# A change to a kernel

A Trainium2 kernel in raw Bass. Each change is traced through the code before it is run; then its result is given, and at the end why.

## The inputs

From the reference program:

~~~python
kernel_name = 'mk_audio_tower_d1_tok_audfeat256_r4_3b5fea'
~~~

The reference program's inputs, by name, type and shape:

~~~text
x: float32 [4, 750, 128]
L0_tok_kernel: float32 [3, 128, 64]
L0_tok_bias: float32 [64]
L0_tok_beta: float32 [64]
L0_tok_moving_mean: float32 [64]
L0_tok_moving_var: float32 [64]
L0_attn_Wqkv: float32 [64, 1536]
L0_attn_bqkv: float32 [1536]
L0_attn_W0: float32 [512, 64]
L0_attn_b0: float32 [64]
L0_ffn_w1s: float32 [255, 64]
L0_ffn_b1s: float32 [255]
L0_ffn_w2s: float32 [255, 64, 64]
L0_ffn_b2s: float32 [255, 64]
~~~

## The kernel

This version passes the check below. Parts that the changes do not touch are left out, as marked.

~~~python
from contextlib import ExitStack
import numpy as np
import concourse.bass as bass
from concourse import mybir
B, NIN, CIN = 4, 750, 128
TAPS, D = 3, 64
N = NIN - TAPS + 1
H = 8
NPAIR = H // 2
DEPTH = 8
NODES = 2 ** DEPTH - 1
LEAVES = 2 ** (DEPTH - 1)
P = 128
NT = -(-N // P)
START = [min(t * P, N - P) for t in range(NT)]
DUP = NT * P - N
# ... lines 17 to 22 stand in the diff
TT = B * NT
XP = 125
XB = NIN // XP
T = B * N
LN_GROUPS = (((0, 0), (0, 1), (0, 2), (1, 1), (1, 2), (1, 3)), ((0, 3), (0, 4), (0, 5), (1, 0), (1, 4), (1, 5)),
# ... lines 28 to 30 left out
PAD = 752
XW = T + 2
LN_GROUPS = (((0, 0), (0, 1), (0, 2), (1, 1), (1, 2), (1, 3)), ((0, 3), (0, 4), (0, 5), (1, 0), (1, 4), (1, 5)),
# ... lines 34 to 41 left out
C_ONE, C_W, C_H, C_ID = D, D + 1, D + 1 + DEPTH, 2 * D + 1 + DEPTH
RW = C_ID + 1
# ... lines 44 to 49 left out
def tower(nc, x, k_tok, bias, beta, mean, var, Wqkv, bqkv, W0, b0, w1s, b1s, w2s, b2s, rows, hbuf, out):
# ... lines 51 to 54 left out
    X = mybir.AxisListType.X
    ctx = ExitStack()
    with ctx:
        def sb(name, shape, dt=f32):
            return ctx.enter_context(nc.sbuf_tensor(name, shape, dt))
        def sem(name):
            return ctx.enter_context(nc.semaphore(name))
# ... lines 62 to 69 left out
        xhT = sb("xhT", [P, XW], f16)
        wq = sb("wq", [P, 2, 2 * H * D + H * D], f16)
        q32 = sb("q32", [P, 2, PAD])
        k32 = sb("k32", [P, 2, PAD])
        qk = sb("qk", [P, 3, PAD])
        va = sb("va", [P, 8 * PAD])
        xrow = sb("xrow", [P, TT, RW])
        xT2 = sb("xT2", [D + 1, NT * P])
        lm = sb("lm", [P, 2, NT, 256])
        L, M = lm[:, 0], lm[:, 1]
        ML = sb("ML", [P, NT, 256])
        gt = sb("gt", [P, NT, LEAVES])
        m7 = sb("m7", [P, TT, LEAVES], bf16)
        run = sb("run", [P, NT + 1, LEAVES], bf16)
        xin = lm[0:XP].rearrange("p a t n -> p (a t n)")[:, 0:B * XB * CIN].rearrange(
            "p (j c) -> p j c", c=CIN)
        xT = ML[:].rearrange("p t n -> p (t n)")[:, 0:B * NIN // 2].bitcast(bf16).rearrange("p (r n) -> p r n", r=B)
# ... lines 87 to 93 stand in the diff
        hn = m7[:].rearrange("p t n -> p (t n)").bitcast(f32).rearrange("p (b t d) -> p b t d", b=B, t=NT)
# ... lines 95 to 111 left out
        cb = sb("cb", [35, H * D], f16)
        pick = sb("pick", [35, 3, P], f16)
        w1n = sb("w1n", [P, 2, D])
        w1T = sb("w1T", [D + 1, 256])
        idf = sb("idf", [P, P])
        idb = sb("idb", [P, P], bf16)
        idh = sb("idh", [P, P], f16)
        tri = sb("tri", [P, P], bf16)
        tri_i = sb("tri_i", [P, P], bf16)
        ones = sb("ones", [P, P], bf16)
        sel = sb("sel", [P, 2])
        valid = sb("valid", [P, NT])
# ... lines 124 to 130 stand in the diff
        rank = sb("rank", [P, TT])
        leaf = sb("leaf", [P, TT])
# ... lines 133 to 152 left out
        yv = va[:, z0 + 2 * DEPTH * D:z0 + 4 * DEPTH * D].rearrange("p (r c) -> p r c", r=2)
        xsT = qk[:].rearrange("p j n -> p (j n)")[:, 0:3 * 512].rearrange("p (r c) -> p r c", r=3)
# ... lines 155 to 160 stand in the diff
        def banks(k):
            return k + 3 * max(0, k - ST_TILES)
        (s_par, s_w, s_bq, s_w0, s_w1, s_b1, s_tab, s_low, s_fill, s_id, s_segs, s_sego) = [
            sem(n) for n in ("params_in", "wqkv_in", "bq_in", "w0_in", "w1_in",
                             "b1_in", "table_in", "low_table_in", "rows_filled", "consts_ready", "own_slots_written",
                             "overflow_written")]
        (s_sgn, s_xtp, s_xtc, s_cv, s_h, s_hn, s_sum, s_rs, s_xn, s_hi, s_xhl, s_xhp, s_xhT, s_wh, s_wq, s_bnb, s_kq,
# ... lines 168 to 175 stand in the diff
        s_xin = [sem(f"x_in{b}") for b in range(B)]
        s_xsr = [sem(f"rows_in{r}") for r in range(NX)]
        s_outr = [sem(f"out_written{r}") for r in range(NO)]
        s_st = [sem(f"stacks_in{r}") for r in range(3)]
        (s_dd, s_ex, s_at, s_wyv, s_hy, s_h2, s_c2, s_ss2, s_xh2, s_ml, s_lg, s_m7, s_rk, s_gelu) = [sem(n) for n in (
            "diag_shifted", "diag_exp", "at_ready", "av_weighted", "av_added", "h2_sums", "ln2_squares", "ln2_sumsq",
            "xhat2_ready", "masked_logits", "path_logits", "leaf_masks", "ranks", "gelu_done")]
# ... lines 183 to 185 left out
        (s_b0, s_bnp, s_bn, s_bq8, s_z7, s_zl, s_xp, s_xc, s_y, s_yv, s_wy, s_sl, s_yo) = [sem(n) for n in (
            "b0_in", "bn_by_feature", "bn_ready", "q_bias_ready", "w7_zeros", "low_zeros", "xs_T", "xsT_copied", "y_ready", "y_moved", "weighted", "levels_summed", "rows_out")]
        vs, ps_, as_ = sem("vector_step"), sem("pool_step"), sem("scalar_step")
        def chain(engine, s):
            n = [0]
            def link(ins):
                n[0] += 1
                ins.then_inc(s, 1)
                engine.wait_ge(s, n[0])
# ... lines 195 to 240 stand in the diff
        freed.update({f: (s_fd, n + 1) for n, f in enumerate(by_dve)})
# ... lines 242 to 254 stand in the diff
            link(ops.tensor_scalar(gt[:, :, 0:LEAVES - 1], L[:, :, 0:LEAVES - 1], 0.0, None, ALU.is_gt))
            for lv in range(DEPTH - 1):
                n = 2 ** lv
                par_ = M[:, :, n - 1:2 * n - 1]
                kid = M[:, :, 2 * n - 1:4 * n - 1].rearrange("p t (n c) -> p t n c", c=2)
                link(ops.tensor_tensor(kid[:, :, :, 1], par_, gt[:, :, n - 1:2 * n - 1], ALU.mult))
                link(ops.tensor_tensor(kid[:, :, :, 0], par_, kid[:, :, :, 1], ALU.subtract))
        def leaf_masks(b, eng, ops, link):
            if b >= 1:
                eng.wait_ge(s_lg, b)
            ops.tensor_tensor(ML[:, :, 0:NODES], M[:, :, 0:NODES], L[:, :, 0:NODES], ALU.mult).then_inc(s_ml, 1)
            t0 = b * NT
            link(ops.tensor_tensor(m7[:, t0:t0 + NT, :], M[:, :, LEAVES - 1:NODES],
                                   valid[:].unsqueeze(2).to_broadcast([P, NT, LEAVES]), ALU.mult))
            if b >= 1:
                link(ops.tensor_tensor(run[:, 0, :], run[:, NT, :], ones[:], ALU.mult))
            for j in range(NT):
                link(ops.tensor_tensor(run[:, j + 1, :], run[:, j, :], m7[:, t0 + j, :], ALU.add))
            eng.sem_inc(s_m7, 1)
        block = ctx.enter_context(nc.Block())
        @block.sync
        def _(sp):
# ... lines 277 to 303 left out
            def h_in(b, groups):
# ... lines 305 to 307 left out
                for t in range(NT):
                    m = min(HALF, CLASS_N[CLASSES[t // 2]] - HALF * (t % 2))
                    r0 = b * N + TOKEN0[t]
                    sp.dma_start(xrow[0:m, b * NT + t, C_H:C_ID], hbuf[r0:r0 + 3 * m - 2:3, :]).then_inc(s_hr[b], 16)
            wv = w2s.rearrange("n d o -> d n o")
# ... lines 313 to 319 stand in the diff
                        sp.wait_ge(s_lo, 2 * w + 1)
                    dst = slice(half_ * D, (half_ + 1) * D)
# ... lines 322 to 341 left out
                if w == 5:
                    sp.dma_start(rows.rearrange("(t p) c -> p t c", p=P),
                                 zrow[:].unsqueeze(1).to_broadcast([P, F_TILES, RW])).then_inc(s_fill, 16)
                if w == 7:
                    sp.dma_start(w7[0:D, :].rearrange("p (n o) -> p n o", o=D),
                                 wv[:, LEAVES - 1:, :]).then_inc(s_tab, 16)
# ... lines 348 to 354 stand in the diff
                if src is bv:
                    sp.wait_ge(s_zl, 1)
                for e0, lvs in LOW:
                    m = 2 ** lvs[-1]
                    dst = tv[rows_, e0:e0 + m * len(lvs), :].rearrange("p (m s) o -> p m s o", s=len(lvs))
# ... lines 360 to 385 left out
        def _(pool):
# ... lines 387 to 471 left out
            def qk_prod(w):
# ... lines 473 to 476 left out
                gp.tensor_tensor(qk[:, w % 3, 0:N], q32[:, w % 2, 0:N], k32[:, w % 2, 0:N],
                                 ALU.mult).then_inc(s_prod, 1)
            def qk_lo(w):
# ... lines 480 to 495 stand in the diff
                link(gp.tensor_scalar(ln2[:, 2, :], ln2[:, 0, :], -1.0 / D, 0.0, ALU.mult, ALU.add))
                link(gp.tensor_tensor(cent[:, 0], xrow[:, bt, C_H:C_ID],
                                      ln2[:, 2, :].unsqueeze(2).to_broadcast([P, NT, D]), ALU.add))
                gp.tensor_tensor(sq[:], cent[:, 0], cent[:, 0], ALU.mult).then_inc(s_c2, 1)
            def ln2_rstd(b):
                pool.wait_ge(s_ss2, b + 1)
                link(gp.tensor_scalar(ln2[:, 2, :], ln2[:, 1, :], 1.0 / D, LN_EPS, ALU.mult, ALU.add))
                link(gp.tensor_tensor(ln2[:, 3, :], ln2[:, 2, :], half[:, 0:NT], ALU.pow))
# ... lines 504 to 511 left out
            def own_slots(b):
                if b == 0:
                    pool.wait_ge(s_fill, 16)
                pool.wait_ge(s_slot, b + 1)
                for t in range(b * NT, (b + 1) * NT):
                    scatter(t, slot, s_segs)
# ... lines 518 to 529 left out
            for u in range(NU + NPAIR):
                b, ph = u // NPAIR - 1, u % NPAIR
# ... lines 532 to 534 left out
                if u + AHEAD < NU:
# ... lines 536 to 564 stand in the diff
            link(gp.memset(xsT[D:P], 0.0))
            pool.sem_inc(s_zl, 1)
# ... lines 567 to 570 left out
            FIRST = 6
# ... lines 572 to 589 left out
        def _(pe):
# ... lines 591 to 598 stand in the diff
                xp = z[:, 0:384].bitcast(bf16).rearrange("p (j n) -> p j n", j=XB)
                for j in range(XB):
                    last = nc.tensor.transpose(xp[:, j, 0:XP], sgn[:, b * XB + j, :], idb[0:XP, 0:XP])
# ... lines 602 to 621 left out
            for n in range(2):
                last = mm(Z[3][:, 512 + n * D:512 + (n + 1) * D], bnp[:, n:n + 1].to_broadcast([D, P]), idf[0:D, 0:D],
                          start=True, stop=True)
# ... lines 625 to 651 stand in the diff
                    last = nc.tensor.transpose(z[0:D, h * D:(h + 1) * D], wst[0:D, g * H * D + h:(g + 1) * H * D:H],
                                               idf[0:D, 0:D])
                last.then_inc(s_full, 1)
            def v_times_w0(g):
# ... lines 656 to 658 left out
                for h in range(H):
                    last = mm(z[:, h * D:(h + 1) * D], wvT[:, h].rearrange("p a c -> p (a c)"), w0n[:, h, :],
                              start=True, stop=True)
                last.then_inc(s_full, 1)
            def v_bias_w0():
                z = take(("cb", 0))
                pe.wait_ge(s_bq, 32)
# ... lines 666 to 683 stand in the diff
                    last = mm(zt, pick[:, g, 0:XP], cb[:, js], start=False, stop=True)
                last.then_inc(s_full, 1)
            def w1_T():
                z = take(("w1", 0))
                pe.wait_ge(s_w1, 32)
# ... lines 689 to 734 stand in the diff
                    xhat_T(f[1], take(f)).then_inc(s_full, 1)
                elif kind == "cv":
                    conv(f[1], take(f)).then_inc(s_full, 1)
# ... lines 738 to 742 left out
                    v_bias_w0()
# ... lines 744 to 764 stand in the diff
                    if u < NU:
                        scores(u, i)
# ... lines 767 to 773 stand in the diff
            mm(U[:, 128:256], og[:].to_broadcast([P, P]), tri[:], start=True, stop=True)
            mm(U[:, 256:257], tri_i[:], og[:], start=True, stop=True).then_inc(s_pre, 1)
# ... lines 776 to 853 left out
        def _(act):
# ... lines 855 to 874 left out
            def xhat_copy(b, z):
                xp = z[:, 0:384].bitcast(f16)
                j = 0
                while j < NT:
                    xb, t = LN_GROUPS[b][j]
# ... lines 880 to 883 left out
                    c1 = min(c0 + n * P, START[-1]) if t < NT - 1 else N
# ... lines 885 to 907 stand in the diff
                act.wait_ge(*freed["cb", 0])
                act.wait_ge(s_id, 2)
                sc_.copy(cb[0:3, :], c32[:, 0, :]).then_inc(s_ch, 1)
            def v_bias_low():
                act.wait_ge(s_cl, 1)
# ... lines 913 to 927 stand in the diff
                elif kind == "wt":
                    if f[1]:
                        act.wait_ge(*full(("wm", f[1] - 1)))
                    sc_.copy(wvT, z[0:D, 0:H * D].rearrange("p (h c) -> p h c", h=H).unsqueeze(2).to_broadcast(
                        [D, H, 2, D])).then_inc(s_fa, 1)
                elif kind == "w1":
                    act.wait_ge(s_id, 2)
# ... lines 935 to 959 stand in the diff
                sc_.copy(mw[:, 0, g * H * D:(g + 1) * H * D], zone(("wm", g))[:, 0:H * D]).then_inc(s_mhi, 1)
            act.wait_ge(s_xtp, 1)
            x_copy(0, Z[0]).then_inc(s_xtc, 1)
# ... lines 963 to 968 left out
            w_hi(2)
# ... lines 970 to 979 stand in the diff
            take(("xh", 1))
            x_hi(2)
            for u in range(NU + NPAIR):
                for i in range(2 * NT):
                    if u < NU:
# ... lines 985 to 997 stand in the diff
            def path_weights(m):
# ... lines 999 to 1023 left out
        def _(dve):
# ... lines 1025 to 1034 left out
            def center(b, z):
# ... lines 1036 to 1049 left out
                link(v.tensor_tensor(sq[:], c, c, ALU.mult))
                link(v.tensor_reduce(l[:, 1, :], sq[:], X, ALU.add))
# ... lines 1052 to 1058 stand in the diff
            def normalise(b):
                l = ln1[:, b % 2]
# ... lines 1061 to 1086 left out
            center(2, zone(("cv", 2)))
# ... lines 1088 to 1122 stand in the diff
                dve.wait_ge(s_mhi, g + 1)
# ... lines 1124 to 1136 stand in the diff
                dve.wait_ge(s_rk, b + 1)
                static_slots(b)
            def take(f):
                kind = f[0]
                if kind == "cv":
                    center(f[1], zone(f))
                elif kind == "wm":
# ... lines 1144 to 1155 stand in the diff
                dve.wait_ge(s_c2, b + 1)
                v.tensor_reduce(ln2[:, 1, :], sq[:], X, ALU.add).then_inc(s_ss2, 1)
            def ln2_last():
                bt = slice((B - 1) * NT, TT)
# ... lines 1160 to 1179 left out
            def path_logits(b):
                dve.wait_ge(s_ml, b + 1)
                for lv in range(DEPTH):
                    n = 2 ** lv
                    last = v.tensor_reduce(lg[:, b * NT:(b + 1) * NT, lv], ML[:, :, n - 1:2 * n - 1], X, ALU.add)
                last.then_inc(s_lg, 1)
                dve.wait_ge(s_lg, b + 1)
            for u in range(NU + NPAIR):
                b, ph = u // NPAIR - 1, u % NPAIR
                for i in range(2 * NT):
                    if u < NU:
# ... lines 1191 to 1218 stand in the diff
            link(v.tensor_scalar(ogi[:, 1:2], ogi[:, 0:1], 5, None, ALU.arith_shift_right))
# ... lines 1220 to 1283 left out
def kernel(**inputs):
# ... lines 1285 to 1289 left out
    for name in _INS:
        a = np.ascontiguousarray(inputs[name])
        arrays[f"in_{name}"] = a
        args.append(nc.dram_tensor(f"in_{name}", a.shape, _mybir.dt.from_np(a.dtype), kind="ExternalInput").ap())
# ... lines 1294 to 1299 left out
~~~

## The check

Each version is built for the chip and then run in the instruction-level simulator with its race detector on. The run must end, and the outputs must be finite and agree with the reference within bounds. A version can fail by a data race, a semaphore race, a deadlock, NaN or inf, wrong values, a read of memory that it has not written, or a refusal by the build. The simulator fills memory that was never written with NaN and refuses most reads of bytes that still belong to an earlier tile.

## Change 1, to the kernel above

~~~diff
--- before.py
+++ after.py
@@ -17,6 +17,8 @@
 CLASSES = (1, 2, 0)
 CLASS_N = {0: 250, 1: 249, 2: 249}
 CLASS_AT = {1: 0, 2: 249, 0: 498}
+PSUM_AT = {1: 0, 2: 249, 0: 512}
+PARTS = {1: (1, 2), 2: (0,)}
 HALF = 125
 KST = [CLASS_AT[c] + HALF * h for c in CLASSES for h in range(2)]
 TOKEN0 = [3 * HALF * h + c for c in CLASSES for h in range(2)]
@@ -87,7 +89,7 @@
         o_mw, o_pr, o_wv, o_end = 3 * H * D, 6 * H * D, 6 * H * D + 2 * NT * P, 8 * H * D + 2 * NT * P
         wst = va[:, 0:o_mw]
         mw = va[:, o_mw:o_pr].bitcast(f16).rearrange("p (a n) -> p a n", a=2)
-        prod = va[:, o_pr:o_wv].rearrange("p (r t a o) -> p r t a o", r=2, t=NT, a=2)
+        prod = va[:, o_pr:o_wv].rearrange("p (r n) -> p r n", r=2)
         wvT = va[0:D, o_wv:o_end].rearrange("p (h a c) -> p h a c", h=H, a=2)
         sgn = qk[0:XP].rearrange("p j n -> p (j n)")[:, 0:B * XB * CIN // 2].bitcast(bf16).rearrange(
             "p (j c) -> p j c", c=CIN)
@@ -124,7 +126,7 @@
         dup_out = sb("dup_out", [P, NT])
         nm = sb("nm", [P, 4, 2 * NT])
         sm = sb("sm", [P, 4, 2 * NT])
-        at = sb("at", [P, 4, 2 * NT])
+        at = sb("at", [P, 8, 2 * NT])
         ln1 = sb("ln1", [P, 2, 4, NT])
         ln2 = sb("ln2", [P, 4, NT])
         lg = sb("lg", [P, TT, DEPTH])
@@ -155,6 +157,7 @@
         NO = 12
         yo = lm[:].rearrange("p a t n -> p (a t n)")[:, 0:NO * D].rearrange("p (r c) -> p r c", r=NO)
         Z = [ctx.enter_context(nc.psum_tensor(f"Z{i}", [P, 1024], f32)) for i in range(4)]
+        E = [Z[3][:, 0:512], Z[3][:, 512:1024]]
         NY = 6
         def y_bank(n):
             return Z[1 + n // 2 % 3][:, 512 * (n % 2):512 * (n % 2) + 512]
@@ -168,8 +171,8 @@
          s_hb) = [sem(n) for n in (
             "signs", "x_blocks_T", "x_blocks_copied", "conv_done", "bn_scaled", "h_ready", "ln_sums", "ln_rstd", "ln_x",
             "x_hi", "x_lo", "xhat_T", "xhat_copied", "wq_hi", "wq_split", "bn_rows", "kq_ready", "h_plus_b0")]
-        (s_full, s_fa, s_fd, s_max, s_qc, s_kc, s_lo, s_prod, s_mhi, s_ch, s_cl, s_cb) = [sem(n) for n in (
-            "psum_filled", "psum_freed_by_act", "psum_freed_by_dve", "maxima", "qk_hi_q", "qk_hi_k", "qk_lo", "qk_prod",
+        (s_full, s_fa, s_fd, s_score, s_exp, s_first, s_pf, s_max, s_qc, s_kc, s_lo, s_prod, s_mhi, s_ch, s_cl, s_cb) = [sem(n) for n in (
+            "bank_filled", "bank_freed_by_act", "bank_freed_by_dve", "scores", "exps", "first_qk_out", "first_qk", "maxima", "qk_hi_q", "qk_hi_k", "qk_lo", "qk_prod",
             "vw0_hi", "bias_row_hi", "bias_row_lo", "bias_rows")]
         s_hw = [sem(f"h_rows_written{g}") for g in range(B)]
         s_hr = [sem(f"h_rows_in{b}") for b in range(B)]
@@ -195,46 +198,50 @@
             return link
         NU = B * NPAIR
         AHEAD = 2
-        FIRST = [("q", 0), ("k", 0), ("q", 1), ("k", 1), ("xb", 2), ("xb", 3), ("xh", 1), ("cv", 2)]
+        LASTB = NU - NPAIR
+        FIRST = [("xb", 2), ("xb", 3), ("xh", 1), ("cv", 2)]
         def fills(u, i):
             b, ph = u // NPAIR - 1, u % NPAIR
             f = []
-            if 1 <= u <= NU and i == 0:
-                f.append(("d", u - 1))
-            if u + AHEAD < NU and i in (1, 3):
-                f.append(("qk"[i // 2], u + AHEAD))
-            f += {(0, 4): [("xh", 2)], (0, 5): [("cv", 3)], (0, 7): [("wt", 0)], (0, 9): [("wm", 0)],
-                  (0, 11): [("wt", 1)], (1, 2): [("wm", 1)], (1, 4): [("xh", 3)], (1, 5): [("wt", 2)],
-                  (1, 7): [("wm", 2)], (1, 9): [("cb", 0)], (1, 11): [("w1", 0)], (2, 5): [("y", 0)],
-                  (2, 9): [("y", 1)]}.get((u, i), [])
-            if 3 <= u <= NU and i == 5:
-                f.append(("y", u - 1))
-            if b >= 0 and ph == 2:
-                f += {5: [("t", b)], 8: [("l", b, 0)], 10: [("l", b, 1)]}.get(i, [])
-            if b >= 1 and (ph == 3 if b < B - 1 else ph == 1) and i == 7:
-                f.append(("r", b - 1))
-            if b == B - 1 and ph == 3 and i == 11:
-                f.append(("r", b))
+            if 1 <= u <= NU and i < 3:
+                f.append(("d", u - 1, i))
+            if u + AHEAD < NU and 3 <= i <= 6:
+                f.append(("q" if i < 5 else "k", u + AHEAD, 2 - i % 2))
+            f += {(0, 1): [("wt", 0)], (0, 7): [("wm", 0)], (0, 8): [("xh", 2)], (0, 9): [("cv", 3)],
+                  (0, 11): [("wt", 1)], (1, 7): [("wm", 1)], (1, 8): [("xh", 3)], (1, 9): [("wt", 2)],
+                  (1, 11): [("wm", 2)], (2, 7): [("cb", 0)], (2, 9): [("w1", 0)]}.get((u, i), [])
+            if 0 <= b < B - 1 and ph < 2 and i in (7, 9, 11):
+                f.append(("yt", b, 3 * ph + (i - 7) // 2))
+            if LASTB < u <= NU and i in (7, 9):
+                f.append(("yp", u - 1, (i - 7) // 2))
+            if 0 <= b < B - 1 and ph == 3:
+                f += {7: [("t", b, 0)], 8: [("t", b, 1)], 9: [("l", b, 0)], 10: [("l", b, 1)], 11: [("l", b, 2)]}.get(i, [])
+            if 1 <= b and ph == 2 and i in (7, 9):
+                f.append(("r", b - 1, (i - 7) // 2))
+            if b == B - 1 and ph == 1:
+                f += {7: [("t", b, 0)], 8: [("t", b, 1)], 9: [("l", b, 0)], 10: [("l", b, 1)], 11: [("l", b, 2)]}.get(i, [])
+            if b == B - 1 and ph == 3 and i in (7, 9):
+                f.append(("r", b, (i - 7) // 2))
             return f
+        def whole(f):
+            return f if f[0] != "d" else f[:2]
+        def jobs(u, i):
+            return [whole(f) for f in fills(u, i) if f[0] != "d" or f[2] == 2]
         BY_ACT = ("q", "k", "xb", "xh", "wt", "cb", "w1", "t", "l")
         def act_takes(u, i):
             u, i = (u, i + 1) if i < 2 * NT - 1 else (u + 1, 0)
-            return [f for f in fills(u, i) if f[0] in BY_ACT]
+            return [f for f in jobs(u, i) if f[0] in BY_ACT]
         def dve_takes(u, i):
             u, i = (u, i - 1) if i else (u - 1, 2 * NT - 1)
-            return [f for f in fills(u, i) if f[0] not in BY_ACT] if u >= 0 else []
+            return [f for f in jobs(u, i) if f[0] not in BY_ACT] if u >= 0 else []
         STEPS = [(u, i) for u in range(NU + NPAIR) for i in range(2 * NT)]
         order, freed = list(FIRST), {}
         by_act = [f for f in FIRST if f[0] in BY_ACT]
         by_dve = [f for f in FIRST if f[0] not in BY_ACT]
         for u, i in STEPS:
-            if u < NU:
-                order.append(("s", u, i))
-                by_act.append(("s", u, i))
-            order += fills(u, i)
+            order += jobs(u, i)
             by_act += act_takes(u, i)
             by_dve += dve_takes(u, i)
-        by_dve.append(("r", B - 1))
         number = {f: n for n, f in enumerate(order)}
         assert sorted(by_act + by_dve, key=str) == sorted(order, key=str)
         freed.update({f: (s_fa, n + 1) for n, f in enumerate(by_act)})
@@ -242,13 +249,15 @@
         def full(f):
             return s_full, number[f] + 1
         def zone(f):
-            return Z[(number[f] + 3) % 4]
+            return E[number[f] % 2]
+        def evacuated(kind, w):
+            return freed[kind, w, 2] if w >= 2 else (s_first, 2 * w + "qk".index(kind) + 1)
         def xhat_ready(n):
             return freed["xh", n - 1] if n > 1 else (s_xhT, 1)
         def v_tile(b, t):
             return divmod(2 * T + b * N + TOKEN0[t], 3)
         def path_masks(b, eng, ops, link):
-            eng.wait_ge(*freed["l", b, 1])
+            eng.wait_ge(*freed["l", b, 2])
             if b >= 1:
                 eng.wait_ge(s_rk, b)
             link(ops.memset(M[:, :, 0:1], 1.0))
@@ -313,7 +322,7 @@
             for w in range(NU):
                 r, c = w % 3, w % 2
                 if w >= 3:
-                    sp.wait_ge(*full(("s", w - 3, 2 * NT - 1)))
+                    sp.wait_ge(s_score, 2 * NT * (w - 2))
                 sp.wait_ge(s_qc, w + 1)
                 for half_ in range(2):
                     if half_:
@@ -348,7 +357,7 @@
                     sp.wait_ge(s_z7, 1)
                     sp.dma_start(w7[D:D + 1, :].rearrange("p (n o) -> p n o", o=D),
                                  b2s[LEAVES - 1:, :].unsqueeze(0)).then_inc(s_tab, 16)
-            sp.wait_ge(*full(("s", NU - 1, 2 * NT - 1)))
+            sp.wait_ge(s_score, 2 * NT * NU)
             tv = wlow.rearrange("p (e o) -> p e o", o=D)
             bv = b2s.unsqueeze(0)
             for rows_, src in ((slice(0, D), wv), (slice(D, D + 1), bv)):
@@ -480,16 +489,25 @@
                 part_lo("q", w)
                 part_lo("k", w)
                 qk_prod(w)
-            def add_heads(w):
-                b = w // NPAIR
-                pool.wait_ge(s_wyv, w + 1)
-                if w % NPAIR == 0:
+            def add_heads(b, t):
+                k = NT * b + t
+                pool.wait_ge(s_wyv, k + 1)
+                if t == 0:
                     pool.wait_ge(s_hb, b + 1)
-                hv = xrow[0:XP, b * NT:(b + 1) * NT, C_H:C_ID]
-                pw = prod[0:XP, w % 2]
+                hv = xrow[0:XP, k, C_H:C_ID]
+                pw = prod[0:XP, k % 2, 0:8 * D]
+                for n in (4 * D, 2 * D, D):
+                    link(gp.tensor_tensor(pw[:, 0:n], pw[:, 0:n], pw[:, n:2 * n], ALU.add))
+                gp.tensor_tensor(hv, hv, pw[:, 0:D], ALU.add).then_inc(s_hy, 1)
+            def add_pair(w):
+                pool.wait_ge(s_wyv, NT * (B - 1) + 2 * (w - LASTB) + 2)
+                if w == LASTB:
+                    pool.wait_ge(s_hb, B)
+                hv = xrow[0:XP, TT - NT:TT, C_H:C_ID]
+                pw = prod[0:XP, w % 2].rearrange("p (t a o) -> p t a o", t=NT, a=2)
                 link(gp.tensor_tensor(hv, hv, pw[:, :, 0, :], ALU.add))
                 gp.tensor_tensor(hv, hv, pw[:, :, 1, :], ALU.add).then_inc(s_hy, 1)
-                pool.wait_ge(s_hy, w + 1)
+                pool.wait_ge(s_hy, NT * (B - 1) + w - LASTB + 1)
             def ln2_squares(b):
                 pool.wait_ge(s_h2, b + 1)
                 bt = slice(b * NT, (b + 1) * NT)
@@ -536,29 +554,30 @@
                     qk_lo(u + AHEAD)
                 if u == 1:
                     token_numbers()
-                if u == 2:
+                if u == 3:
                     h_bias(0)
                     h_bias(1)
                     h_bias(2)
                     h_bias(3)
-                    add_heads(0)
-                    add_heads(1)
-                if 3 <= u < NU:
-                    add_heads(u - 1)
-                if 0 <= b < B - 1 and ph == 3:
-                    path_masks(b, pool, gp, link)
-                if 1 <= b and ph == 0:
-                    leaf_masks(b - 1, pool, gp, link)
-                if b >= 2 and ph == 0:
-                    own_slots(b - 2)
-                if 0 <= b < B - 1 and ph == 1:
+                if 0 <= b < B - 1 and ph < 2:
+                    for t in range(3 * ph, 3 * ph + 3):
+                        add_heads(b, t)
+                if LASTB < u < NU:
+                    add_pair(u - 1)
+                if 0 <= b < B - 1 and ph == 2:
                     ln2_squares(b)
                     ln2_rstd(b)
                     ln2_x(b)
-                if b == B - 1 and ph == 1:
-                    ln2_rstd(b)
+                if 1 <= b and ph == 0:
+                    path_masks(b - 1, pool, gp, link)
+                if 1 <= b and ph == 1:
+                    leaf_masks(b - 1, pool, gp, link)
+                if b >= 2 and ph == 3:
+                    own_slots(b - 2)
+                if u == NU:
+                    ln2_rstd(B - 1)
                     pool.sem_inc(s_rs2, 1)
-            pool.wait_ge(*full(("s", NU - 1, 2 * NT - 1)))
+            pool.wait_ge(s_score, 2 * NT * NU)
             link(gp.memset(wlow[D:P, :], 0.0))
             pool.sem_inc(s_zl, 1)
             pool.wait_ge(*full(("d", NU - 1)))
@@ -591,8 +610,8 @@
             mm = nc.tensor.matmul
             pe.wait_ge(s_id, 1)
             def take(f):
-                if number[f] >= 4:
-                    pe.wait_ge(*freed[order[number[f] - 4]])
+                if number[f] >= 2:
+                    pe.wait_ge(*freed[order[number[f] - 2]])
                 return zone(f)
             def x_blocks(b, z):
                 pe.wait_ge(s_sgn, b + 1)
@@ -625,27 +644,27 @@
             last.then_inc(s_bnb, 1)
             conv(1, Z[1][:, 512:1024]).then_inc(s_cv, 1)
             xhat_T(0, Z[2]).then_inc(s_xhp, 1)
-            def project(kind, w):
+            def project(kind, w, part, z):
                 b, j = divmod(w, NPAIR)
-                z = take((kind, w))
                 pe.wait_ge(*xhat_ready(GROUPS_FOR[kind][b]))
                 base = "qkv".index(kind) * T + b * N
-                for c in CLASSES:
+                for c in PARTS[part]:
                     r0, g = divmod(base + c, 3)
-                    at0, n = CLASS_AT[c], CLASS_N[c]
-                    cuts = [(at0, 512), (512, at0 + n)] if at0 < 512 < at0 + n else [(at0, at0 + n)]
                     for a in range(2):
-                        for e0, e1 in cuts:
-                            last = mm(z[:, e0:e1], wq[:, a, g * H * D + j * P:g * H * D + (j + 1) * P],
-                                      xhT[:, r0 + e0 - at0:r0 + e1 - at0], start=(a == 0), stop=(a == 1))
-                last.then_inc(s_full, 1)
-            def diagonal(w):
-                z = take(("d", w))
-                pe.wait_ge(s_prod, w + 1)
-                for t in range(NT):
+                        last = mm(z[:, PSUM_AT[c] % 512:PSUM_AT[c] % 512 + CLASS_N[c]],
+                                  wq[:, a, g * H * D + j * P:g * H * D + (j + 1) * P],
+                                  xhT[:, r0:r0 + CLASS_N[c]], start=(a == 0), stop=(a == 1))
+                return last
+            def diagonal(w, n):
+                if n == 0:
+                    take(("d", w))
+                    pe.wait_ge(s_prod, w + 1)
+                z = zone(("d", w))
+                for t in range(2 * n, 2 * n + 2):
                     last = mm(z[0:XP, t:t + NT + 1:NT], qk[:, w % 3, KST[t]:KST[t] + XP], sel[:],
                               start=True, stop=True)
-                last.then_inc(s_full, 1)
+                if n == 2:
+                    last.then_inc(s_full, 1)
             def v_weights_T(g):
                 z = take(("wt", g))
                 for h in range(H):
@@ -666,18 +685,24 @@
                 for h in range(H):
                     last = mm(z[0:3, h * D:(h + 1) * D], bqn[0:D, :, h], w0n[:, h, :], start=True, stop=True)
                 last.then_inc(s_full, 1)
-            def heads_out(w):
-                b, j = divmod(w, NPAIR)
-                z = take(("y", w))
-                if w == 0:
+            def heads_out(b, t):
+                z = take(("yt", b, t))
+                if b == 0 and t == 0:
                     pe.wait_ge(*freed["wm", 2])
                     pe.wait_ge(s_cb, 1)
                     pe.wait_ge(s_id, 2)
                 pe.wait_ge(*xhat_ready(GROUPS_FOR["v"][b]))
+                r0, g = v_tile(b, t)
+                for a in range(2):
+                    mm(z[0:XP, :], xhT[:, r0:r0 + XP], mw[:, a, g * H * D:(g + 1) * H * D], start=(a == 0), stop=False)
+                mm(z[0:XP, :], pick[:, g, 0:XP], cb[:], start=False, stop=True).then_inc(s_full, 1)
+            def pair_out(w, n):
+                b, j = divmod(w, NPAIR)
+                z = take(("yp", w, n))
                 js = slice(j * P, (j + 1) * P)
-                for t in range(NT):
+                for t in range(4 * n, min(4 * n + 4, NT)):
                     r0, g = v_tile(b, t)
-                    zt = z[0:XP, t * P:(t + 1) * P]
+                    zt = z[0:XP, t % 4 * P:(t % 4 + 1) * P]
                     for a in range(2):
                         mm(zt, xhT[:, r0:r0 + XP], mw[:, a, g * H * D + j * P:g * H * D + (j + 1) * P],
                            start=(a == 0), stop=False)
@@ -689,46 +714,53 @@
                 nc.tensor.transpose(z[0:D, 0:P], w1n[:, 0, :], idf[:])
                 nc.tensor.transpose(z[0:D, P:NODES], w1n[0:NODES - P, 1, :],
                                     idf[0:NODES - P, 0:NODES - P]).then_inc(s_full, 1)
-            def x2_T(b):
-                z = take(("t", b))
+            def x2_T(b, n):
+                z = take(("t", b, n))
                 pe.wait_ge(s_xh2, b + 1)
-                for t in range(NT):
-                    last = nc.tensor.transpose(z[0:D + 1, t * P:(t + 1) * P], xrow[:, b * NT + t, 0:D + 1], idf[:])
+                for t in range(3):
+                    last = nc.tensor.transpose(z[0:D + 1, t * P:(t + 1) * P], xrow[:, b * NT + 3 * n + t, 0:D + 1], idf[:])
                 last.then_inc(s_full, 1)
             def logits(b, n):
                 z = take(("l", b, n))
                 if n == 0:
                     pe.wait_ge(s_b1, 16)
-                    pe.wait_ge(*freed["t", b])
-                for t in range(3):
-                    last = mm(z[:, t * 256:(t + 1) * 256], xT2[:, (3 * n + t) * P:(3 * n + t + 1) * P], w1T[:],
+                    pe.wait_ge(*freed["t", b, 1])
+                for t in range(2):
+                    last = mm(z[:, t * 256:(t + 1) * 256], xT2[:, (2 * n + t) * P:(2 * n + t + 1) * P], w1T[:],
                               start=True, stop=True)
                 last.then_inc(s_full, 1)
-            def ranks(b):
-                z = take(("r", b))
+            def ranks(b, n):
+                z = take(("r", b, n))
                 pe.wait_ge(s_m7, b + 1)
-                for t in range(NT):
-                    mm(z[:, t * P:(t + 1) * P], tri[:], m7[:, b * NT + t, :], start=True, stop=False)
-                    last = mm(z[:, t * P:(t + 1) * P], ones[:], run[:, t, :], start=False, stop=True)
+                for t in range(3):
+                    mm(z[:, t * P:(t + 1) * P], tri[:], m7[:, b * NT + 3 * n + t, :], start=True, stop=False)
+                    last = mm(z[:, t * P:(t + 1) * P], ones[:], run[:, 3 * n + t, :], start=False, stop=True)
                 last.then_inc(s_full, 1)
             def scores(u, i):
                 hd, t = divmod(i, NT)
-                z = take(("s", u, i))
+                n = 2 * NT * u + i
+                z = Z[n % 3]
+                if n >= 3:
+                    pe.wait_ge(s_exp, n - 2)
+                else:
+                    pe.wait_ge(s_first, n + 2)
                 if i == 0:
                     pe.wait_ge(s_st[u % 3], 16 * 8 * (u // 3 + 1))
                 for a in range(2):
                     for c0, c1 in ((0, 512), (512, N)):
                         last = mm(z[0:XP, c0:c1], kst[:, u % 3, a, hd, KST[t]:KST[t] + XP],
                                   qst[:, u % 3, hd, c0:c1], start=(a == 0), stop=(a == 1))
-                last.then_inc(s_full, 1)
+                last.then_inc(s_score, 1)
             def fill(f):
                 kind = f[0]
                 if kind in "qk":
-                    project(*f)
+                    project(*f, take(f)).then_inc(s_full, 1)
                 elif kind == "d":
-                    diagonal(f[1])
-                elif kind == "y":
-                    heads_out(f[1])
+                    diagonal(f[1], f[2])
+                elif kind == "yt":
+                    heads_out(f[1], f[2])
+                elif kind == "yp":
+                    pair_out(f[1], f[2])
                 elif kind == "xb":
                     x_blocks(f[1], take(f)).then_inc(s_full, 1)
                 elif kind == "xh":
@@ -744,21 +776,25 @@
                 elif kind == "w1":
                     w1_T()
                 elif kind == "t":
-                    x2_T(f[1])
+                    x2_T(f[1], f[2])
                 elif kind == "l":
                     logits(f[1], f[2])
                 else:
-                    ranks(f[1])
+                    ranks(f[1], f[2])
+            def first_project(kind, w, z):
+                project(kind, w, 1, z[:, 0:512])
+                project(kind, w, 2, z[:, 512:1024]).then_inc(s_pf, 1)
             pe.wait_ge(s_bn, 1)
             pe.wait_ge(s_wq, 3)
-            project("q", 0)
+            first_project("q", 0, Z[3])
             pe.wait_ge(s_xtc, 2)
-            project("k", 0)
+            first_project("k", 0, Z[0])
             pe.wait_ge(s_h, 2)
-            project("q", 1)
+            first_project("q", 1, Z[1])
             pe.wait_ge(s_xhT, 1)
-            project("k", 1)
-            for f in FIRST[4:]:
+            first_project("k", 1, Z[2])
+            pe.wait_ge(s_first, 1)
+            for f in FIRST:
                 fill(f)
             for u in range(NU + NPAIR):
                 for i in range(2 * NT):
@@ -767,7 +803,7 @@
                     for f in fills(u, i):
                         fill(f)
             pe.wait_ge(s_m7, B)
-            pe.wait_ge(*freed["r", B - 1])
+            pe.wait_ge(*freed["r", B - 1, 1])
             U = Z[3]
             mm(U[:, 0:1], run[:, NT, :], ones[:, 0:1], start=True, stop=True).then_inc(s_cnt, 1)
             pe.wait_ge(s_og, 1)
@@ -885,23 +921,23 @@
                     last = sc_.copy(xhT[:, xb * N + c0:xb * N + c1], xp[:, j * P:j * P + c1 - c0])
                     j += n
                 return last
-            def qk_out(kind, w):
+            def qk_out(kind, w, part, z):
                 b, j = divmod(w, NPAIR)
-                if w == 0:
-                    act.wait_ge(s_bq8, 1)
-                act.wait_ge(*full((kind, w)))
-                if w >= 2:
+                if w >= 2 and part == 1:
                     act.wait_ge(s_prod, w - 1)
-                z = zone((kind, w))
                 dst = {"q": q32, "k": k32}[kind][:, w % 2]
                 base = "qkv".index(kind) * T + b * N
-                for c in CLASSES:
+                for c in PARTS[part]:
                     g = (base + c) % 3
                     bv = (bq8 if kind == "q" else bq)[:, g * NPAIR + j:g * NPAIR + j + 1]
-                    cs = slice(CLASS_AT[c], CLASS_AT[c] + CLASS_N[c])
-                    last = sc_.activation(dst[:, cs], z[:, cs], ACT.Identity, bias=bv,
+                    last = sc_.activation(dst[:, CLASS_AT[c]:CLASS_AT[c] + CLASS_N[c]],
+                                          z[:, PSUM_AT[c] % 512:PSUM_AT[c] % 512 + CLASS_N[c]], ACT.Identity, bias=bv,
                                           scale=D ** -0.5 if kind == "q" else 1.0)
-                last.then_inc(s_fa, 1)
+                return last
+            def first_out(kind, w, z):
+                act.wait_ge(s_pf, 2 * w + "qk".index(kind) + 1)
+                qk_out(kind, w, 1, z[:, 0:512])
+                qk_out(kind, w, 2, z[:, 512:1024]).then_inc(s_first, 1)
             def v_bias_rows():
                 act.wait_ge(*full(("cb", 0)))
                 sc_.copy(c32[:, 0, :], zone(("cb", 0))[0:3, 0:H * D]).then_inc(s_fa, 1)
@@ -913,15 +949,14 @@
                 sc_.copy(cb[32:35, :], c32[:, 1, :]).then_inc(s_cb, 1)
             def take(f):
                 kind = f[0]
-                if kind in "qk":
-                    qk_out(*f)
-                    return
                 if kind == "cb":
                     v_bias_rows()
                     return
                 act.wait_ge(*full(f))
                 z = zone(f)
-                if kind == "xb":
+                if kind in "qk":
+                    qk_out(*f, z).then_inc(s_fa, 1)
+                elif kind == "xb":
                     x_copy(f[1], z).then_inc(s_fa, 1)
                 elif kind == "xh":
                     xhat_copy(f[1], z).then_inc(s_fa, 1)
@@ -935,25 +970,26 @@
                     sc_.mul(w1T[0:D, NODES:256], idf[0:D, 0:1], 0.0)
                     sc_.copy(w1T[0:D, 0:NODES], z[0:D, 0:NODES]).then_inc(s_fa, 1)
                 elif kind == "t":
-                    if f[1]:
-                        act.wait_ge(*full(("l", f[1] - 1, 1)))
-                    sc_.copy(xT2[:], z[0:D + 1, 0:NT * P]).then_inc(s_fa, 1)
+                    _, b, n = f
+                    if b and n == 0:
+                        act.wait_ge(*full(("l", b - 1, 2)))
+                    sc_.copy(xT2[:, 384 * n:384 * n + 384], z[0:D + 1, 0:384]).then_inc(s_fa, 1)
                 else:
                     _, b, n = f
                     if b >= 1 and n == 0:
                         act.wait_ge(s_m7, b)
-                    sc_.copy(L[:, 3 * n:3 * n + 3, :].rearrange("p t n -> p (t n)"), z[:, 0:768]).then_inc(s_fa, 1)
+                    sc_.copy(L[:, 2 * n:2 * n + 2, :].rearrange("p t n -> p (t n)"), z).then_inc(s_fa, 1)
             def exps(u, i):
                 n = 2 * NT * u + i
                 act.wait_ge(s_max, n + 1)
                 if i == 0 and u >= 4:
                     act.wait_ge(s_at, u - 3)
-                z = zone(("s", u, i))[0:XP, 0:N]
+                z = Z[n % 3][0:XP, 0:N]
                 sc_.activation(z, z, ACT.Exp, bias=nm[0:XP, u % 4, i:i + 1],
-                               accum_out=sm[0:XP, u % 4, i:i + 1]).then_inc(s_fa, 1)
+                               accum_out=sm[0:XP, u % 4, i:i + 1]).then_inc(s_exp, 1)
             def diag_exp(w):
                 act.wait_ge(s_dd, w + 1)
-                av = at[0:XP, w % 4]
+                av = at[0:XP, w % 8]
                 sc_.activation(av, av, ACT.Exp).then_inc(s_ex, 1)
             def vw0_hi(g):
                 act.wait_ge(*full(("wm", g)))
@@ -970,10 +1006,11 @@
             x_hi(0)
             act.wait_ge(s_xhp, 1)
             xhat_copy(0, Z[2]).then_inc(s_xhT, 1)
-            take(("q", 0))
-            take(("k", 0))
-            take(("q", 1))
-            take(("k", 1))
+            act.wait_ge(s_bq8, 1)
+            first_out("q", 0, Z[3])
+            first_out("k", 0, Z[0])
+            first_out("q", 1, Z[1])
+            first_out("k", 1, Z[2])
             take(("xb", 2))
             take(("xb", 3))
             x_hi(1)
@@ -985,13 +1022,13 @@
                         exps(u, i)
                     for f in act_takes(u, i):
                         take(f)
-                    if (u, i) in ((0, 9), (1, 2), (1, 7)):
-                        vw0_hi({0: 0, 2: 1, 7: 2}[i] if u else 0)
-                    if (u, i) == (1, 0):
+                    if (u, i) in ((0, 7), (1, 7), (1, 11)):
+                        vw0_hi(u + i // 11)
+                    if (u, i) == (1, 4):
                         x_hi(3)
-                    if (u, i) == (1, 11):
+                    if (u, i) == (2, 9):
                         v_bias_low()
-                    if 1 <= u <= NU and i == 2:
+                    if 1 <= u <= NU and i == 4:
                         diag_exp(u - 1)
             act.wait_ge(s_zl, 2)
             sc_.activation(warm[:], half[0:1, 0:1], ACT.Gelu)
@@ -1052,7 +1089,7 @@
                 v.tensor_scalar(l[:, 2, :], l[:, 1, :], 1.0 / D, LN_EPS, ALU.mult, ALU.add).then_inc(s_sum, 1)
             def hi_cast(kind, w):
                 n = "qk".index(kind)
-                dve.wait_ge(*freed[kind, w])
+                dve.wait_ge(*evacuated(kind, w))
                 if w >= 2:
                     dve.wait_ge(s_st[(w - 2) % 3], 16 * 8 * ((w - 2) // 3 + 1))
                 v.tensor_copy(hl[:, w % 2, n, 0, 0:N], (q32, k32)[n][:, w % 2, 0:N]).then_inc((s_qc, s_kc)[n], 1)
@@ -1088,35 +1125,53 @@
             normalise(2)
             def maxima(u, i):
                 n = 2 * NT * u + i
-                dve.wait_ge(*full(("s", u, i)))
-                v.tensor_reduce(nm[0:XP, u % 4, i:i + 1], zone(("s", u, i))[0:XP, 0:N], X, ALU.max,
+                dve.wait_ge(s_score, n + 1)
+                v.tensor_reduce(nm[0:XP, u % 4, i:i + 1], Z[n % 3][0:XP, 0:N], X, ALU.max,
                                 negate=True).then_inc(s_max, 1)
             def diag_shift(w):
                 dve.wait_ge(s_max, 2 * NT * (w + 1))
                 dve.wait_ge(*full(("d", w)))
-                v.tensor_tensor(at[0:XP, w % 4], zone(("d", w))[0:XP, 0:2 * NT], nm[0:XP, w % 4],
+                v.tensor_tensor(at[0:XP, w % 8], zone(("d", w))[0:XP, 0:2 * NT], nm[0:XP, w % 4],
                                 ALU.add).then_inc(s_dd, 1)
                 dve.wait_ge(s_dd, w + 1)
                 dve.sem_inc(s_fd, 1)
             def diag_weights(w):
-                dve.wait_ge(*freed["s", w, 2 * NT - 1])
+                dve.wait_ge(s_exp, 2 * NT * (w + 1))
                 link(v.reciprocal(sm[0:XP, w % 4], sm[0:XP, w % 4]))
                 dve.wait_ge(s_ex, w + 1)
-                v.tensor_tensor(at[0:XP, w % 4], at[0:XP, w % 4], sm[0:XP, w % 4], ALU.mult).then_inc(s_at, 1)
-            def weigh_heads(w):
+                v.tensor_tensor(at[0:XP, w % 8], at[0:XP, w % 8], sm[0:XP, w % 4], ALU.mult).then_inc(s_at, 1)
+            def weigh_heads(b, t):
+                k = NT * b + t
+                dve.wait_ge(s_at, NPAIR * (b + 1))
+                dve.wait_ge(*full(("yt", b, t)))
+                if k >= 2:
+                    dve.wait_ge(s_hy, k - 1)
+                w0 = NPAIR * b % 8
+                av = at[0:XP, w0:w0 + NPAIR, :].rearrange("p j (a t) -> p t j a", a=2)[:, t].unsqueeze(3).to_broadcast(
+                    [XP, NPAIR, 2, D])
+                v.tensor_tensor(prod[0:XP, k % 2, 0:8 * D].rearrange("p (j a o) -> p j a o", j=NPAIR, a=2),
+                                zone(("yt", b, t))[0:XP].rearrange("p (j a o) -> p j a o", j=NPAIR, a=2),
+                                av, ALU.mult).then_inc(s_wyv, 1)
+                dve.wait_ge(s_wyv, k + 1)
+                dve.sem_inc(s_fd, 1)
+            def weigh_pair(w, n):
+                k = NT * (B - 1) + 2 * (w - LASTB) + n
                 dve.wait_ge(s_at, w + 1)
-                dve.wait_ge(*full(("y", w)))
-                if w >= 2:
-                    dve.wait_ge(s_hy, w - 1)
-                av = at[0:XP, w % 4].rearrange("p (a t) -> p t a", a=2).unsqueeze(3).to_broadcast([XP, NT, 2, D])
-                v.tensor_tensor(prod[0:XP, w % 2], zone(("y", w))[0:XP, 0:NT * P].rearrange(
-                    "p (t a o) -> p t a o", t=NT, a=2), av, ALU.mult).then_inc(s_wyv, 1)
-                dve.wait_ge(s_wyv, w + 1)
+                dve.wait_ge(*full(("yp", w, n)))
+                if n == 0:
+                    dve.wait_ge(s_hy, NT * (B - 1) + max(0, w - LASTB - 1))
+                ts = slice(4 * n, min(4 * n + 4, NT))
+                m = ts.stop - ts.start
+                av = at[0:XP, w % 8].rearrange("p (a t) -> p t a", a=2)[:, ts].unsqueeze(3).to_broadcast([XP, m, 2, D])
+                v.tensor_tensor(prod[0:XP, w % 2].rearrange("p (t a o) -> p t a o", t=NT, a=2)[:, ts],
+                                zone(("yp", w, n))[0:XP, 0:m * P].rearrange("p (t a o) -> p t a o", t=m, a=2),
+                                av, ALU.mult).then_inc(s_wyv, 1)
+                dve.wait_ge(s_wyv, k + 1)
                 dve.sem_inc(s_fd, 1)
             def last_heads(w):
                 hv = xrow[0:XP, TT - NT:TT, C_H:C_ID]
-                pw = prod[0:XP, w % 2]
-                dve.wait_ge(s_hy, w)
+                pw = prod[0:XP, w % 2].rearrange("p (t a o) -> p t a o", t=NT, a=2)
+                dve.wait_ge(s_hy, NT * (B - 1) + w - LASTB)
                 link(v.tensor_tensor(hv, hv, pw[:, :, 0, :], ALU.add))
                 v.tensor_tensor(hv, hv, pw[:, :, 1, :], ALU.add).then_inc(s_hy, 1)
             def vw0_lo(g):
@@ -1124,13 +1179,16 @@
                 gs = slice(g * H * D, (g + 1) * H * D)
                 v.tensor_tensor(mw[:, 1, gs], zone(("wm", g))[:, 0:H * D], mw[:, 0, gs],
                                 ALU.subtract).then_inc(s_fd, 1)
-            def ranks(b):
+            def ranks(b, n):
                 bt = slice(b * NT, (b + 1) * NT)
-                dve.wait_ge(*full(("r", b)))
+                t0 = b * NT + 3 * n
+                dve.wait_ge(*full(("r", b, n)))
                 rm = gt[:]
-                link(v.tensor_tensor(rm, zone(("r", b))[:, 0:NT * P].rearrange("p (t n) -> p t n", t=NT), m7[:, bt, :],
-                                     ALU.mult))
+                link(v.tensor_tensor(rm[:, 3 * n:3 * n + 3], zone(("r", b, n))[:, 0:384].rearrange("p (t n) -> p t n", t=3),
+                                     m7[:, t0:t0 + 3, :], ALU.mult))
                 dve.sem_inc(s_fd, 1)
+                if n == 0:
+                    return
                 v.tensor_reduce(rank[:, bt], rm, X, ALU.add).then_inc(s_rk, 1)
                 if b < B - 1:
                     path_logits(b)
@@ -1144,12 +1202,14 @@
                     vw0_lo(f[1])
                 elif kind == "d":
                     diag_shift(f[1])
-                elif kind == "y":
-                    weigh_heads(f[1])
+                elif kind == "yt":
+                    weigh_heads(f[1], f[2])
+                elif kind == "yp":
+                    weigh_pair(f[1], f[2])
                 else:
-                    ranks(f[1])
+                    ranks(f[1], f[2])
             def ln2_sums(b):
-                dve.wait_ge(s_hy, NPAIR * (b + 1))
+                dve.wait_ge(s_hy, NT * (b + 1) if b < B - 1 else NT * b + NPAIR)
                 bt = slice(b * NT, (b + 1) * NT)
                 v.tensor_reduce(ln2[:, 0, :], xrow[:, bt, C_H:C_ID], X, ALU.add).then_inc(s_h2, 1)
             def ln2_sumsq(b):
@@ -1191,28 +1251,27 @@
                         maxima(u, i)
                     for f in dve_takes(u, i):
                         take(f)
-                    if (u, i) == (1, 1):
+                    if (u, i) == (1, 3):
                         normalise(3)
-                    if (u, i) == (1, 11):
+                    if (u, i) == (2, 9):
                         dve.wait_ge(s_ch, 1)
                         v.tensor_tensor(c32[:, 1, :], c32[:, 0, :], cb[0:3, :], ALU.subtract).then_inc(s_cl, 1)
-                    if 1 <= u <= NU and i == 4:
+                    if 1 <= u <= NU and i == 5:
                         diag_weights(u - 1)
-                    if u + AHEAD < NU and i in (3, 5):
-                        hi_cast("qk"[i // 4], u + AHEAD)
-                    if u == NU and i == 6:
+                    if u + AHEAD < NU and i in (6, 9):
+                        hi_cast("qk"[i // 9], u + AHEAD)
+                    if 0 <= b < B - 1 and ph == 2 and i == 2:
+                        ln2_sums(b)
+                    if 0 <= b < B - 1 and ph == 3 and i == 0:
+                        ln2_sumsq(b)
+                    if u == NU and i == 10:
                         last_heads(NU - 1)
-                    if b >= 0 and ph == (1 if b < B - 1 else 0) and i == (1 if b < B - 1 else 7):
-                        ln2_sums(b)
-                    if 0 <= b < B - 1 and ph == 2 and i == 2:
-                        ln2_sumsq(b)
-                    if b == B - 1 and ph == 1 and i == 1:
+                        ln2_sums(B - 1)
                         ln2_last()
-                    if b == B - 1 and ph == 3 and i == 10:
+                    if b == B - 1 and ph == 3 and i == 7:
                         path_masks(b, dve, v, link)
                         leaf_masks(b, dve, v, link)
                         path_logits(b)
-            take(("r", B - 1))
             U = Z[3]
             dve.wait_ge(s_cnt, 1)
             link(v.tensor_scalar(ogi[:, 0:1], U[:, 0:1], -1.0, float(G - 1), ALU.add, ALU.max))
~~~

### Trace

1. Hunks in order.
 - Constants: `PSUM_AT`, `PARTS` split a 748-column projection into two banks.
 - `prod` becomes two flat rows; `at` grows from 4 to 8 rows.
 - `E` is the two 512-column halves of `Z[3]`.
 - New semaphores `s_score`, `s_exp`, `s_first`, `s_pf`.
 - `fills`/`jobs`/`order`: scores leave the common ring; jobs `yt`, `yp`, split `q`,`k`,`t`,`l`,`r`,`d` enter it. `zone` alternates over `E`.
 - Sync waits move to `s_score`.
 - Pool: `add_heads(b, t)`, `add_pair(w)`, a new schedule per `u`.
 - PE: `take` with distance 2, split producers, scores into `Z[n % 3]`.
 - ACT: split `qk_out`, `first_out`, `exps` on `s_exp`.
 - DVE: `weigh_heads(b, t)`, `weigh_pair(w, n)`, split `ranks`, moved LN2 calls.

2. Numbers. N = 748, NT = 6, NPAIR = 4, NU = 16, `LASTB` = 12, B = 4. `prod` holds 2·6·128 = 1536 words, so each row has 768. `add_heads` uses 8·64 = 512 of them; `add_pair` uses 6·2·64 = 768. Both fit. `at` grows by 4·12·4 = 192 bytes per partition, small; the full SBUF total cannot be formed from the printed lines.

3. Do the PSUM outputs each stay in one bank? Part 1 of a projection covers columns 0..249 and 249..498, part 2 covers 512..762 reduced modulo 512 to 0..250. Each is within 512. The PSUM page of the Trainium skill limits one matmul output to one bank, and says a `first_mm` clears bits over the bank. Class 1 finishes its `a` = 0, 1 pair before class 2 starts, and class 2 uses other columns, so no open group loses its bits. `logits` writes 2·256 = 512, `ranks` and `x2_T` 384, `heads_out` 512. All fit.

4. Can the first scores overwrite undrained projections? Scores n = 0, 1, 2 use Z[0], Z[1], Z[2] and wait `s_first` ≥ 2, 3, 4. `first_out` drains Z[3], Z[0], Z[1], Z[2] in that order, so value 2 means Z[0] is read. The first ring fill goes into E[0], in Z[3], after `pe.wait_ge(s_first, 1)`. For n = 3 the wait is `s_exp` ≥ 1, the exp of n = 0 in the same Z[0]. Those waits cover the reuse.

5. Does the `E` ring go round in ordinary trips? For u = 4 the jobs are d at i = 2, q at 3 and 4, k at 5 and 6, yt(0,0) at 7, yt(0,1) at 9, yt(0,2) at 11. ACT takes the job of step i+1 after exp i, DVE takes the job of step i−1 after maximum i. yt(0,2) needs two jobs earlier, yt(0,0), freed: DVE frees it after the maximum of step 8, which needs only the score of step 8, issued before. The ring advances.

6. Middle trip of the head sums, u = 4 and 5. `weigh_heads(0, t)` waits `s_at` ≥ 4; `diag_weights(3)` supplies the fourth at u = 4, i = 5, before the first take at i = 8. For k = 2 it waits `s_hy` ≥ 1, the Pool's `add_heads(0, 0)`, which waits `s_wyv` ≥ 1. Pool at u = 4 reaches it after `qk_lo(6)`. k = 5 is taken at (6, 0), and `ln2_sums(0)` at (6, 2) waits `s_hy` ≥ 6. The order on DVE is right there.

7. Is the later use of the path data reachable? At u = 7 come t and l; Pool runs `path_masks(0)` at u = 8 and `leaf_masks(0)` at u = 9; ranks fill at u = 10, i = 7 and 9, with `s_m7` ≥ 1. `path_masks(1)` at u = 12 waits `s_rk` ≥ 1, given after (10, 10). This chain moves forward.

8. The last batches: `yt` needs `0 <= b < B - 1 and ph < 2`, with b = u // 4 − 1. For b = 2 this is u = 12 (t = 0, 1, 2) and u = 13 (t = 3, 4, 5). `yp` needs `LASTB < u <= NU`, so it starts at u = 13 too. At u = 13, step 7 holds yt(2,3) then yp(12,0); step 9 holds yt(2,4) then yp(12,1); step 11 holds yt(2,5). Does the DVE order agree with the counts?

9. On DVE, after the maximum at (13, 8), `weigh_heads(2, 3)` runs with k = 15. It waits `s_hy` ≥ 14, raises `s_wyv` to 16 and frees its bank. Then comes `weigh_pair(12, 0)`, where n == 0 gives `dve.wait_ge(s_hy, NT * (B - 1) + max(0, w - LASTB - 1))` = 18 + max(0, −1) = 18.

10. Who can bring `s_hy` to 18? Printed increments are `add_heads` (one per k), `add_pair` and `last_heads`. Eighteen needs `add_heads(2, 4)` and `add_heads(2, 5)`, k = 16 and 17. Pool at u = 13 loops t = 3, 4, 5 before `add_pair(12)`. `add_heads(2, 3)` waits `s_wyv` ≥ 16 and passes, making `s_hy` 16. `add_heads(2, 4)` waits `s_wyv` ≥ 17. The seventeenth increment is that of `weigh_heads(2, 4)`, which stands behind `weigh_pair(12, 0)` in the DVE stream. DVE waits for 18 with `s_hy` at 16, Pool waits for 17 with `s_wyv` at 16. `last_heads` is on DVE much later. Nothing else printed raises either semaphore, and the wait constants of `ln2_sums` (6 per batch) agree that the count is one per `add_heads`.

11. Could PE release it? PE fills yp(12,0) after two k parts are freed, then at step 9 needs yt(2,3) freed, which is done, and fills yt(2,4). It then stops at yp(12,1), which needs yp(12,0) freed by DVE. PE stopping changes no semaphore that DVE or Pool awaits. The cycle is closed on every schedule.

12. Other places, briefly. `at` row w % 8 is rewritten for w = 8 at u = 9, on the same DVE stream long after batch 0's weights were read through `s_wyv` waits. `nm` row reuse follows `diag_weights`, which waits `s_exp` for all 12 exps. No earlier failure shows in those lines.

13. Weighing: the schedule puts yp of pair 12 in among the last three tiles of batch 2, while the DVE wait and the Pool order demand those tiles first. That is certain once u = 13 is reached, and no earlier fault was found. The forecast is a deadlock between DVE at `weigh_pair(12, 0)` and Pool at `add_heads(2, 4)`.

Verdict before the run: it deadlocks (chance of passing: 3 in 100).

### Result

The version deadlocked.

~~~text
DeadlockException: Deadlock detected!
simulate(): machine quiescent with 52 timeline(s) still parked — deadlock:
  core 0 I-10366: parked on SemWait { wait: SyncWait { sync_type: semaphore, id: 183, ant_name: Some("av_added"), wait_mode: sem_ge_imm, wait_value: Some(18), wait_reg: None }, receive_overhead_ns: 7 }
  core 0 I-301: parked on SemWait { wait: SyncWait { sync_type: semaphore, id: 140, ant_name: Some("qk_lo"), wait_mode: sem_ge_imm, wait_value: Some(32), wait_reg: None }, receive_overhead_ns: 0 }
  core 0 I-3132: parked on SemWait { wait: SyncWait { sync_type: semaphore, id: 132, ant_name: Some("bank_freed_by_dve"), wait_mode: sem_ge_imm, wait_value: Some(37), wait_reg: None }, receive_overhead_ns: 29 }
~~~

## Trying a fix

Steps 9 and 10 found this cycle: "av_added" 18 is the wait of `weigh_pair(12, 0)`. "bank_freed_by_dve" 37 is PE needing that job's bank for yp(12,1). "qk_lo" 32 shows Pool still in `qk_lo(15)`, behind `hi_cast("k", 15)` on DVE, so "av_added" stood at 15.

~~~diff
--- before.py
+++ after.py
@@ -211,8 +211,10 @@
                   (0, 11): [("wt", 1)], (1, 7): [("wm", 1)], (1, 8): [("xh", 3)], (1, 9): [("wt", 2)],
                   (1, 11): [("wm", 2)], (2, 7): [("cb", 0)], (2, 9): [("w1", 0)]}.get((u, i), [])
-            if 0 <= b < B - 1 and ph < 2 and i in (7, 9, 11):
-                f.append(("yt", b, 3 * ph + (i - 7) // 2))
-            if LASTB < u <= NU and i in (7, 9):
-                f.append(("yp", u - 1, (i - 7) // 2))
+            tile_steps = (7, 8, 9) if u == LASTB + 1 else (7, 9, 11)
+            pair_steps = (10, 11) if u == LASTB + 1 else (7, 9)
+            if 0 <= b < B - 1 and ph < 2 and i in tile_steps:
+                f.append(("yt", b, 3 * ph + tile_steps.index(i)))
+            if LASTB < u <= NU and i in pair_steps:
+                f.append(("yp", u - 1, pair_steps.index(i)))
             if 0 <= b < B - 1 and ph == 3:
                 f += {7: [("t", b, 0)], 8: [("t", b, 1)], 9: [("l", b, 0)], 10: [("l", b, 1)], 11: [("l", b, 2)]}.get(i, [])
~~~

At u = 13 DVE now weighs tiles 3, 4, 5 at steps 8, 9, 10, and pair 12 at (13, 11) and (14, 0). Tile 4 needs only `s_hy` 15, already given at u = 12, so the k cast at step 9 still runs and Pool can reach 18. Each ring fill finds its bank freed by the maximum of an issued score. Totals and counts stay unchanged. The risk is a later fault, in the last batches or left-out lines, that the deadlock hid. Chance of passing: 77 in 100.

The patched version passed the check.

The pass confirms that the order at u = 13 cures the fault, and no wait is loosened; the patched version was not run on a chip. It gives up only the gaps between those fills and pair 12's earlier places. That Pool was in `qk_lo(15)` behind the cast rests on the left-out `part_lo`. "Steps 9 and 10 found this cycle" is too strong: they found the wait for 18 and a cycle through `add_heads(2, 4)`, not the way through the cast to which the "qk_lo" line points. "Each ring fill finds its bank freed by the maximum" is false: `yt`(2,3) and `yt`(2,4) reuse banks that ACT frees after `k` jobs.

## Why change 1 failed

Waits on one engine's stream are met in order, by the code. A wait for a count can therefore not be met by increments that need work queued behind it on the same stream. Before the change all head sums were one kind of job, one per pair in pair order, and `weigh_heads` waited only for the sum of two pairs earlier. A chip would hang too, since the waits are unsatisfiable.

The trace in hindsight. Steps 8 to 10 decided it: the interleaving at u = 13, the wait for 18, and the increments behind it.

Step 10 is false in "DVE waits for 18 with `s_hy` at 16, Pool waits for 17 with `s_wyv` at 16", and so in "passes, making `s_hy` 16". The "qk_lo" wait is unmet, so Pool had likely not left `qk_lo`(15), and `s_hy` stood at 15. The k `hi_cast` at i = 9 was overlooked. Step 10 is also false in "The seventeenth increment is that of `weigh_heads(2, 4)`": `weigh_pair` raises `s_wyv` too, so in DVE order the seventeenth is that of `weigh_pair(12, 0)`, which its own wait holds back. For the same reason "Nothing else printed raises either semaphore" is false. Step 13 repeats the error in "Pool at `add_heads(2, 4)`"; that cycle is real but lies behind the one met first. `part_lo`'s own wait is not printed; the message shows only that the 32nd "qk_lo" count never came.

Step 11's account of PE stopping at `yp`(12,1) holds.

To carry over. When jobs on an in-order stream wait for counts, compare their order with the order in which the producer can raise those counts, above all at a trip where two job kinds interleave, and include every other job queued behind the blocked wait, such as a cast the producer needs first.
